# A change to a kernel

A Trainium2 kernel in Tile for eight cores. Each change is traced through the code before it is run; then its result is given, and at the end why.

## The inputs

From the reference program:

~~~python
kernel_name = 'mk_recurrent_d1_jaxref_r8_742706'
~~~

The reference program's inputs, by name, type and shape, before any split over the cores:

~~~text
L0_attn_hidden_states: bfloat16 [4, 512, 256]
L0_attn_in_proj_w: bfloat16 [1344, 256]
L0_attn_conv_w: bfloat16 [768, 4]
L0_attn_conv_b: bfloat16 [768]
L0_attn_dt_bias: bfloat16 [64]
L0_attn_A_log: bfloat16 [64]
L0_attn_D: bfloat16 [64]
L0_attn_norm_w: bfloat16 [512]
L0_attn_out_proj_w: bfloat16 [256, 512]
L0_ffn_w_gate_up: bfloat16 [2048, 256]
L0_ffn_w_proj: bfloat16 [256, 1024]
~~~

## The kernel

This version passes the check below.

~~~python
import numpy as np
import ml_dtypes
import concourse.bass as bass
from concourse import mybir
BF = mybir.dt.bfloat16
F32 = mybir.dt.float32
ACT = mybir.ActivationFunctionType
OP = mybir.AluOpType
AX = mybir.AxisListType
G8 = [list(range(8))]
A8 = ("core_a", "core_b", "hbm")
def input_shard_spec():
    return {
        "L0_attn_hidden_states": (("core_a", "core_b"), None, None),
        "L0_ffn_w_gate_up": (A8, None),
        "L0_ffn_w_proj": (None, A8),
    }
LV = (64, 32, 16, 8, 4, 2)
def _decay_masks():
    k = np.arange(128)[:, None]
    s = np.arange(128)[None, :]
    c = [k > s]
    for m in LV[1:]:
        c.append((k > s) & (s % (2 * m) < m) & (k < 2 * m * (s // (2 * m)) + m))
    c.append((k == s + 1) & (s % 2 == 0))
    r = []
    for m in LV:
        t = np.arange(128)
        t = t[t % (2 * m) >= m][None, :]
        r.append((k >= 2 * m * (t // (2 * m)) + m) & (k <= t))
    r.append(k <= s)
    return np.concatenate(c + r, 1).astype(ml_dtypes.bfloat16)
def _pair_masks():
    s = np.arange(128)[:, None]
    t = np.arange(128)[None, :]
    c = [(s == t)]
    for m in LV[1:] + (1,):
        c.append((s // (2 * m) == t // (2 * m)) & (s % (2 * m) < m) & (t % (2 * m) >= m))
    return np.concatenate(c, 1).astype(ml_dtypes.bfloat16)
def kernel(tc, ins, outs):
    nc = tc.nc
    x_d = ins["L0_attn_hidden_states"]
    win_d = ins["L0_attn_in_proj_w"]
    cw_d = ins["L0_attn_conv_w"]
    cb_d = ins["L0_attn_conv_b"]
    out = outs[0]
    dm_d = nc.inline_tensor(_decay_masks(), name="dm_tab")
    pm_np = _pair_masks()
    pm_d = nc.inline_tensor(np.ascontiguousarray(pm_np[:, 128:]), name="pm_tab")
    id_np = np.concatenate([pm_np[:, :128], np.zeros((128, 1)), np.ones((128, 1))], 1).astype(ml_dtypes.bfloat16)
    id_d = nc.inline_tensor(id_np, name="id_tab")
    with tc.sbuf_pool(name="sb", bufs=1) as sb, tc.psum_pool(name="ps", bufs=4) as pp:
        def T(shape, dt, name):
            return sb.tile(shape, dt, name=name)
        def PS(shape=(128, 512), dt=F32, tag="pt"):
            return pp.tile(list(shape), dt, name=tag, tag=tag)
        wall = T([128, 8, 512], BF, "wall")
        wpj = T([128, 8, 256], BF, "wpj")
        Sall = T([128, 8, 512], BF, "Sall")
        oall = [T([128, 8, 256], BF, f"oall{b}") for b in range(2)]
        with tc.manual_schedule():
            def load_w(eng, dst, g, q):
                eng.dma_start(
                    out=dst[64 * q:64 * q + 64, :, :],
                    in_=win_d[512 * g:512 * g + 512, :].rearrange("(h k q) d -> q h k d", k=4, q=2)[q],
                )
            xt = T([128, 4, 256], BF, "xt")
            nc.sync.dma_start(out=xt[:], in_=x_d[0].rearrange("(b p) d -> p b d", p=128))
            nc.scalar.preload_act_table_set("natural_log_exp_and_others")
            cwx = T([128, 4, 4], BF, "cwx")
            cwB = T([128, 2, 4], BF, "cwB")
            idt = T([128, 130], BF, "idt")
            nc.scalar.dma_start(out=idt[:], in_=id_d[:, :])
            winB = T([64, 5, 256], BF, "winB")
            winX = T([128, 4, 256], BF, "winX")
            winG = T([128, 4, 256], BF, "winG")
            nc.sync.dma_start(out=winB[:], in_=win_d[1024:1344, :].rearrange("(k p) d -> p k d", p=64))
            for q in range(2):
                nc.scalar.dma_start(out=cwx[64 * q:64 * q + 64], in_=cw_d[0:512, :].rearrange("(h k q) i -> q h k i", k=4, q=2)[q])
            load_w(nc.sync, winX, 1, 0)
            load_w(nc.gpsimd, winX, 1, 1)
            nc.gpsimd.dma_start(out=cwB[:], in_=cw_d[512:768, :].rearrange("(k p) i -> p k i", p=128))
            alog = T([128, 64], BF, "alog")
            nc.gpsimd.dma_start(out=alog[:], in_=ins["L0_attn_A_log"][:].unsqueeze(0).broadcast_to([128, 64]))
            dtb = T([1, 64], BF, "dtb")
            nc.gpsimd.dma_start(out=dtb[:], in_=ins["L0_attn_dt_bias"][:].unsqueeze(0))
            cbr = T([1, 768], BF, "cbr")
            nc.gpsimd.dma_start(out=cbr[:], in_=cb_d[:].unsqueeze(0))
            load_w(nc.sync, winG, 0, 0)
            load_w(nc.sync, winG, 0, 1)
            fw = T([128, 12, 64], BF, "fw")
            nc.sync.dma_start(out=fw[:, 0:8, :], in_=ins["L0_ffn_w_gate_up"].rearrange("(r p) (g e) -> p r g e", p=128, e=64))
            nc.sync.dma_start(out=fw[:, 8:12, :], in_=ins["L0_ffn_w_proj"].rearrange("(r p) (g e) -> p r g e", p=128, e=64))
            dm = T([128, 1408], BF, "dm")
            nc.sync.dma_start(out=dm[:], in_=dm_d[:, :])
            dsk = T([128, 64], BF, "dsk")
            nc.gpsimd.dma_start(out=dsk[:], in_=ins["L0_attn_D"][:].unsqueeze(0).broadcast_to([128, 64]))
            wout = T([128, 2, 512], BF, "wout")
            nc.sync.dma_start(out=wout[:], in_=ins["L0_attn_out_proj_w"].rearrange("(r p) c -> p r c", p=128))
            pm = T([128, 768], BF, "pm")
            nc.sync.dma_start(out=pm[:], in_=pm_d[:, :])
            nw = T([128, 512], BF, "nw")
            nc.gpsimd.dma_start(out=nw[:], in_=ins["L0_attn_norm_w"][:].unsqueeze(0).broadcast_to([128, 512]))
            with tc.collective(replica_groups=G8, shared_outs=[wall[:], wpj[:], Sall[:], oall[0][:], oall[1][:]], sems=6) as cc:
                _body(nc, tc, sb, T, PS, cc, locals())
def _body(nc, tc, sb, T, PS, cc, L):
    (xt, idt, winB, winX, winG, cwx, cwB, dtb, alog, cbr, dm, fw, dsk, pm, wout, nw, wall, wpj, Sall, oall, out) = (
        L[n] for n in "xt idt winB winX winG cwx cwB dtb alog cbr dm fw dsk pm wout nw wall wpj Sall oall out".split())
    sem_w, sem_p, sem_s, *sem_o = cc.sems
    V, P, A = nc.vector, nc.gpsimd, nc.scalar
    ident = idt[:, 0:128]
    def bc(ap, n):
        return ap.unsqueeze(1).broadcast_to([128, n, 64])
    def ph(ap):
        return ap.rearrange("s b (p h) -> s b p h", h=64)
    def ph1(ap):
        return ap.rearrange("s (p h) -> s p h", h=64)
    def wb(w2):
        return w2.unsqueeze(2).broadcast_to([128, 2, 8, 64])
    ep = T([128, 4], F32, "ep")
    V.memset(ep[:, 0:1], 1e-5)
    V.memset(ep[:, 1:2], float(np.finfo(np.float32).eps))
    mh = T([128, 2], F32, "mh")
    V.memset(mh[:], -0.5)
    ones = T([128, 256], BF, "ones")
    V.memset(ones[:], 1.0)
    def warm(n, tag="pt"):
        pwm = PS(tag=tag)
        for _ in range(n):
            nc.tensor.matmul(pwm[:, 0:256], lhsT=ones[:, 0:128], rhs=ones[:], start=True, stop=True)
    warm(14)
    pid_v = V.partition_id()
    half_v = pid_v % 2
    prv = nc.s_assert_within(pid_v - half_v, 0, 7)
    own = [nc.s_assert_within(half_v * 2 + b, 0, 3) for b in range(2)]
    st = T([128, 3, 6], F32, "st")
    mv = T([128, 3, 2], F32, "mv")
    def xown(b):
        return xt[:, bass.ds(own[b], 1), :].rearrange("p a d -> p (a d)") if b < 2 else xt[:, 1, :]
    for b in range(3):
        V.bn_stats(out=st[:, b, :], in_=xown(b))
    for b in range(3):
        V.bn_aggr(out=mv[:, b, :], in_=st[:, b, :])
    cwf = T([128, 6, 4], F32, "cwf")
    dgB = T([128, 2, 4, 128], BF, "dgB")
    dgX = [T([128, 4, 128], BF, f"dgX{k}") for k in range(4)]
    def diag(eng, k, i):
        o = dgB[:, k - 4, i, :] if k >= 4 else dgX[k][:, i, :]
        eng.tensor_scalar(out=o, in0=ident, scalar1=cwf[:, k, i:i + 1], scalar2=None, op0=OP.mult)
    rl = T([128, 3], F32, "rl")
    rs = T([128, 3], F32, "rs")
    A.activation(out=rl[:], in_=mv[:, :, 1], func=ACT.Ln, bias=ep[:, 0:1])
    A.activation(out=rs[:], in_=rl[:], func=ACT.Exp, scale=-0.5)
    flag = T([128, 1], F32, "flag")
    V.tensor_copy(flag[:], idt[:, bass.ds(128 + half_v, 1)])
    P.tensor_copy(cwf[:, 0:4], cwx[:])
    V.tensor_copy(cwf[:, 4:6], cwB[:])
    for i in range(2):
        diag(V, 5, i)
    xn = T([128, 3, 256], BF, "xn")
    rsh = T([128, 1], F32, "rsh")
    V.tensor_tensor(out=rsh[:], in0=rs[:, 2:3], in1=flag[:], op=OP.mult)
    for b in range(3):
        V.tensor_scalar(out=xn[:, b, :], in0=xown(b), scalar1=mv[:, b, 0:1], scalar2=rsh[:] if b == 2 else rs[:, b:b + 1], op0=OP.subtract, op1=OP.mult)
    for k, i in ((5, 2), (5, 3)):
        diag(V, k, i)
    for k in (3, 2):
        for i in range(4):
            diag(P, k, i)
    winT = T([128, 2, 512], BF, "winT")
    wgT = T([128, 2, 512], BF, "wgT")
    winBT = T([128, 2, 320], BF, "winBT")
    xnT = T([128, 2, 260], BF, "xnT")
    def copy(eng, out, in_):
        if eng is A:
            A.copy(out=out, in_=in_)
        else:
            eng.tensor_copy(out, in_)
    def w_tr(src, m, n, tag="pt"):
        pt = PS((128, 2, 512), BF, tag)
        for k in range(n):
            for kd in range(2):
                nc.tensor.transpose(pt[:, kd, m * k:m * k + m], src[:, k, kd * 128:kd * 128 + 128], ident[0:m, 0:m])
        return pt
    ptB = w_tr(winB, 64, 5)
    A.copy(out=winBT[:], in_=ptB[:, :, 0:320])
    ptX = w_tr(winX, 128, 4)
    pz = PS((128, 2, 64), tag="py")
    pbc = PS((128, 2, 256), tag="py")
    for j in range(2):
        nc.tensor.matmul(pbc[:, j, :], lhsT=cbr[0:1, 512 + 128 * j:640 + 128 * j], rhs=ones[0:1, :], start=j == 0, stop=False)
    pt = PS((128, 2, 512), BF)
    for b in range(2):
        for kd in range(2):
            nc.tensor.transpose(pt[:, kd, b * 128:b * 128 + 128], xn[:, b, kd * 128:kd * 128 + 128], ident)
    for kd in range(2):
        nc.tensor.transpose(pt[:, kd, 256:288], xn[96:128, 2, kd * 128:kd * 128 + 128], ident[96:128, 96:128])
    nc.tensor.matmul(pz[:], lhsT=ones[0:1, 0:128], rhs=dtb[0:1, :].unsqueeze(1).broadcast_to([1, 2, 64]), start=True, stop=False)
    V.tensor_copy(xnT[:, :, 4:260], pt[:, :, 0:256])
    V.tensor_copy(xnT[:, :, 1:4], pt[:, :, 285:288])
    A.copy(out=winT[:], in_=ptX[:])
    pcx = []
    for b in range(2):
        px = PS(tag="py")
        nc.tensor.matmul(px[:], lhsT=ones[0:1, 0:128], rhs=cbr[0:1, 0:512].rearrange("o (h p) -> o p h", p=8), start=True, stop=False)
        pcx.append(px)
    eA = T([128, 64], F32, "eA")
    A.activation(out=eA[:], in_=alog[:], func=ACT.Exp)
    for k, i in ((4, 0), (4, 1), (4, 2), (4, 3)):
        diag(V, k, i)
    for b in range(2):
        for kd in range(2):
            nc.tensor.matmul(pz[:, b, :], lhsT=xnT[:, kd, 4 + 128 * b:132 + 128 * b], rhs=winBT[:, kd, 256:320], start=False, stop=b == 1 and kd == 1)
    az = T([128, 2, 64], F32, "az")
    A.activation(out=az[:], in_=pz[:], func=ACT.Abs)
    ez = T([128, 2, 64], F32, "ez")
    A.activation(out=ez[:], in_=az[:], func=ACT.Exp, scale=-1.0)
    lz = T([128, 2, 64], F32, "lz")
    A.activation(out=lz[:], in_=ez[:], func=ACT.Ln, bias=1.0)
    xbB = T([128, 2, 260], BF, "xbB")
    xbX = T([128, 4, 260], BF, "xbX")
    pxk = {}
    def proj(k):
        px = pxk[k] = PS()
        for kd in range(2):
            lhsT = winBT[:, kd, 128 * (k - 4):128 * (k - 3)] if k >= 4 else winT[:, kd, 128 * k:128 * k + 128]
            nc.tensor.matmul(px[:, 0:259], lhsT=lhsT, rhs=xnT[:, kd, 1:260], start=kd == 0, stop=kd == 1)
    def proj_out(k, eng):
        copy(eng, xbB[:, k - 4, 1:260] if k >= 4 else xbX[:, k, 1:260], pxk[k][:, 0:259])
    proj(5)
    proj(4)
    for k in range(4):
        proj(k)
    proj_out(5, V)
    for k in range(4):
        proj_out(k, A)
    dtf = T([128, 2, 64], F32, "dtf")
    dt = T([128, 2, 64], BF, "dt")
    dA = T([128, 2, 2, 64], BF, "dA")
    proj_out(4, V)
    V.scalar_tensor_tensor(out=dtf[:], in0=pz[:], scalar=0.0, in1=lz[:], op0=OP.max, op1=OP.add)
    for q in range(2):
        V.scalar_tensor_tensor(out=dA[:, :, q, :], in0=dtf[:], scalar=-1.0, in1=bc(eA[:], 2), op0=OP.mult, op1=OP.mult)
    P.tensor_copy(dt[:], dtf[:])
    wop = T([128, 2, 512], BF, "wop")
    def wop_part(r):
        P.tensor_tensor(out=wop[:, r, :].rearrange("m (p h) -> m p h", h=64), in0=wout[:, r, :].rearrange("m (h p) -> m p h", p=8), in1=nw[:].rearrange("m (h p) -> m p h", p=8), op=OP.mult)
    for r in range(2):
        wop_part(r)
    dA2 = dA[:, :, 0, :]
    wE = T([128, 2, 2, 64], BF, "wE")
    wL = T([128, 7, 2, 64], BF, "wL")
    sfx = dm[:, 0:128]
    pw = PS((128, 4, 128))
    nc.tensor.matmul(pw[:, 0, 0:64], lhsT=sfx, rhs=dA[:, 0, 0, :], start=True, stop=False)
    nc.tensor.matmul(pw[:, 0, 0:64], lhsT=ones[:, 0:128], rhs=dA[:, 1, 0, :], start=False, stop=True)
    nc.tensor.matmul(pw[:, 0, 64:128], lhsT=sfx, rhs=dA[:, 1, 0, :], start=True, stop=True)
    nc.tensor.matmul(pw[:, 1, 0:64], lhsT=sfx, rhs=dA[:, 0, 0, :], start=True, stop=True)
    nc.tensor.matmul(pw[:, 1, 64:128], lhsT=ones[:, 0:128], rhs=dA[:, 0, 0, :], start=True, stop=True)
    nc.tensor.matmul(pw[:, 2, :], lhsT=dm[0:64, 0:128], rhs=dA[0:64, :, 0, :], start=True, stop=True)
    nc.tensor.matmul(pw[:, 3, :], lhsT=dm[:, 128:256], rhs=dA2, start=True, stop=True)
    pw2 = PS((128, 4, 128))
    for j in range(4):
        nc.tensor.matmul(pw2[:, j, :], lhsT=dm[:, 128 * (j + 2):128 * (j + 3)], rhs=dA2, start=True, stop=True)
    pw3 = PS((128, 4, 128))
    nc.tensor.matmul(pw3[:, 0, :], lhsT=dm[:, 768:896], rhs=dA2, start=True, stop=True)
    pwt = []
    for b in range(2):
        p_ = PS(tag=("pt", "py")[b])
        nc.tensor.matmul(p_[:], lhsT=dA[:, b].rearrange("k q h -> k (q h)"), rhs=dm[:, 896:1408], start=True, stop=True)
        pwt.append(p_)
    A.activation(out=wE[:], in_=pw[:, 0:2, :].rearrange("p i (b h) -> p i b h", b=2), func=ACT.Exp)
    A.activation(out=wL[:, 0:2], in_=pw[:, 2:4, :].rearrange("p i (b h) -> p i b h", b=2), func=ACT.Exp)
    A.activation(out=wL[:, 2:6], in_=pw2[:].rearrange("p i (b h) -> p i b h", b=2), func=ACT.Exp)
    A.activation(out=wL[:, 6], in_=pw3[:, 0, :].rearrange("p (b h) -> p b h", b=2), func=ACT.Exp)
    wT = []
    for b in range(2):
        w_ = T([128, 512], BF, f"wT{b}")
        A.activation(out=w_[:], in_=pwt[b][:], func=ACT.Exp)
        wT.append(w_)
    A.preload_act_table_set("silu_and_others")
    MAGIC = 12582912.0
    absum = T([128, 12], F32, "absum")
    scb = T([128, 12], BF, "scb")
    rsc = T([128, 12], F32, "rsc")
    qr = T([128, 12, 64], BF, "qr")
    qw = T([128, 12, 64], BF, "qw")
    V.tensor_reduce(out=absum[:], in_=fw[:], axis=AX.X, op=OP.add, apply_absolute_value=True)
    for i in range(4):
        diag(V, 0, i)
    V.tensor_scalar(out=scb[:], in0=absum[:], scalar1=1.0 / 64, scalar2=1e-8, op0=OP.mult, op1=OP.max)
    diag(V, 1, 0)
    V.reciprocal(out=rsc[:], in_=scb[:])
    diag(V, 1, 1)
    V.tensor_tensor(out=qr[:], in0=fw[:], in1=rsc[:].unsqueeze(2).broadcast_to([128, 12, 64]), op=OP.mult)
    diag(V, 1, 2)
    V.tensor_scalar(out=qr[:], in0=qr[:], scalar1=-1.0, scalar2=1.0, op0=OP.max, op1=OP.min)
    diag(V, 1, 3)
    V.tensor_scalar(out=qr[:], in0=qr[:], scalar1=MAGIC, scalar2=-MAGIC, op0=OP.add, op1=OP.add)
    V.tensor_tensor(out=qw[:], in0=qr[:], in1=scb[:].unsqueeze(2).broadcast_to([128, 12, 64]), op=OP.mult)
    BC = T([128, 2, 256], BF, "BC")
    BT, CT = BC[:, 0, :], BC[:, 1, :]
    for j in (1, 0):
        for i in range(4):
            nc.tensor.matmul(pbc[:, j, :], lhsT=dgB[:, j, i, :], rhs=xbB[:, j, 1 + i:257 + i], start=False, stop=i == 3 and j == 0)
    xs = T([128, 2, 512], BF, "xs")
    for b in range(2):
        for k in (3, 2, 0, 1):
            for i in range(4):
                nc.tensor.matmul(pcx[b][:, 128 * k:128 * k + 128], lhsT=xbX[:, k, 1 + i + 128 * b:129 + i + 128 * b], rhs=dgX[k][:, i, :], start=False, stop=k == 1 and i == 3)
    A.activation(out=BC[:], in_=pbc[:], func=ACT.Silu)
    for b in range(2):
        A.activation(out=xs[:, b, :], in_=pcx[b][:], func=ACT.Silu)
    pb = PS((128, 2, 128), BF)
    for c in range(2):
        nc.tensor.transpose(pb[:, c, :], BT[:, 128 * c:128 * c + 128], ident)
    pg = PS((128, 4, 128))
    nc.tensor.matmul(pg[:, 0:2, :], lhsT=BT[:, 0:128], rhs=CT, start=True, stop=True)
    nc.tensor.matmul(pg[:, 2, :], lhsT=BT[:, 128:256], rhs=CT[:, 128:256], start=True, stop=True)
    ptq = PS((128, 8, 128), BF)
    qf = qw[:].rearrange("p g e -> p (g e)")
    for kd in range(2):
        for r in range(2):
            nc.tensor.transpose(ptq[:, kd * 2 + r, :], qf[:, r * 256 + kd * 128:r * 256 + kd * 128 + 128], ident)
    for r in range(2):
        nc.tensor.transpose(ptq[:, 4 + r, :], qf[:, 512 + r * 128:640 + r * 128], ident)
    ptG = w_tr(winG, 128, 4)
    warm(4, "py")
    Bt = T([128, 2, 128], BF, "Bt")
    xdt = T([128, 2, 512], BF, "xdt")
    XE = T([128, 2, 512], BF, "XE")
    Gs = T([128, 3, 128], BF, "Gs")
    Dx = T([128, 2, 512], BF, "Dx")
    A.copy(out=Bt[:], in_=pb[:])
    qs = T([128, 768], BF, "qs")
    A.copy(out=qs[:], in_=ptq[:, 0:6, :].rearrange("p a b -> p (a b)"))
    A.copy(out=Gs[:], in_=pg[:, 0:3, :])
    for b in range(2):
        V.tensor_tensor(out=ph1(xdt[:, b, :]), in0=ph1(xs[:, b, :]), in1=bc(dt[:, b, :], 8), op=OP.mult)
    Xe = T([128, 512], BF, "Xe")
    P.tensor_tensor(out=ph1(Xe[:]), in0=ph1(xdt[:, 0, :]), in1=bc(wE[:, 1, 0], 8), op=OP.mult)
    i_w = cc.remote_dma_broadcast_einops(wall[:], qs[:, 0:512], remote_sem=sem_w, repeat="R p f -> S p R f")
    A.copy(out=wgT[:], in_=ptG[:])
    woT = T([128, 4, 256], BF, "woT")
    pwo = PS((128, 4, 256), BF, "py")
    for r in range(2):
        for k in range(4):
            nc.tensor.transpose(pwo[:, k, r * 128:r * 128 + 128], wop[:, r, 128 * k:128 * k + 128], ident)
    sg = T([128, 4, 256], BF, "sg")
    pgts = []
    for k2 in range(2):
        pgt = PS((128, 2, 256), tag="py")
        for k in range(2):
            for kd in range(2):
                nc.tensor.matmul(pgt[:, k, :], lhsT=wgT[:, kd, 256 * k2 + 128 * k:256 * k2 + 128 * k + 128], rhs=xnT[:, kd, 4:260], start=kd == 0, stop=kd == 1)
        pgts.append(pgt)
    def gate(k2):
        A.activation(out=sg[:, 2 * k2:2 * k2 + 2, :], in_=pgts[k2][:], func=ACT.Silu)
    GM = [T([128, 6, 128], BF, f"GM{b}") for b in range(2)]
    gd = T([128, 2], F32, "gd")
    wD = T([128, 2, 64], BF, "wD")
    junk = T([128, 4, 128], BF, "junk")
    def gmask(eng, b):
        eng.tensor_tensor(out=GM[b][:], in0=Gs[:, 2 * b, :].unsqueeze(1).broadcast_to([128, 6, 128]), in1=pm[:].rearrange("s (m t) -> s m t", t=128), op=OP.mult)
    X = [T([128, 2, 512], BF, f"X{j}") for j in range(7)]
    def build(j, eng):
        eng.tensor_tensor(out=ph(X[j][:]), in0=ph(xdt[:]), in1=wb(wL[:, j]), op=OP.mult)
    build(6, P)
    build(0, V)
    gmask(V, 0)
    build(1, V)
    gmask(V, 1)
    build(2, V)
    build(3, V)
    for b in range(2):
        V.tensor_tensor(out=ph1(XE[:, b, :]), in0=ph1(xdt[:, b, :]), in1=bc(wE[:, 0, b, :], 8), op=OP.mult)
    def tsel(ap, m):
        return ap.rearrange("p k (n j) -> p k n j", j=2 * m)[:, :, :, m:2 * m]
    tt = {}
    def level_pair(j2, b):
        pj = PS((128, 2, 4, 64))
        for i in range(2):
            j = 2 * j2 + i
            m = LV[j]
            for k in range(4):
                if j == 0:
                    nc.tensor.matmul(pj[:, i, k, :], lhsT=X[0][0:64, b, 128 * k:128 * k + 128], rhs=Gs[0:64, 2 * b, 64:128], start=True, stop=True)
                else:
                    rhs = GM[b][:, j - 1, :].rearrange("s (n j) -> s n j", j=2 * m)[:, :, m:2 * m]
                    nc.tensor.matmul(pj[:, i, k, :].rearrange("c (n j) -> c n j", j=m), lhsT=X[j][:, b, 128 * k:128 * k + 128], rhs=rhs, start=True, stop=True)
        ev = sb.tile([128, 2, 4, 64], BF, name="ev", bufs=4)
        A.copy(out=ev[:], in_=pj[:])
        return ev
    def scale_pair(j2, b, ev):
        t_ = T([128, 2, 4, 64], BF, f"tt{j2}{b}")
        V.tensor_tensor(out=t_[:], in0=ev[:], in1=wT[b][:, 128 * j2:128 * j2 + 128].rearrange("c (i t) -> c i t", i=2).unsqueeze(2).broadcast_to([128, 2, 4, 64]), op=OP.mult)
        tt[j2, b] = t_
    hT = T([128, 8, 256], BF, "hT")
    hsq = T([128, 8, 256], BF, "hsq")
    def ffn(b, mm):
        tk = slice(128 * b, 128 * b + 128)
        pgu = PS((128, 4, 128))
        for i, src in enumerate((mm, 4 + mm)):
            for j in range(2):
                for kd in range(2):
                    nc.tensor.matmul(pgu[:, 2 * i + j, :], lhsT=wall[:, src, kd * 256 + j * 128:kd * 256 + j * 128 + 128], rhs=xnT[:, kd, 4 + 128 * b:132 + 128 * b], start=kd == 0, stop=kd == 1)
        u = sb.tile([128, 2, 128], BF, name="u", bufs=3)
        A.activation(out=u[:], in_=pgu[:, 0:2, :], func=ACT.Silu)
        h_ = hT[:, 2 * mm:2 * mm + 2, tk]
        V.tensor_tensor(out=h_, in0=u[:], in1=pgu[:, 2:4, :], op=OP.mult)
        (V if (b, mm) == (1, 3) else P).tensor_tensor(out=hsq[:, 2 * mm:2 * mm + 2, tk], in0=h_, in1=h_, op=OP.mult)
    pys = {}
    def y_first(b):
        py = pys[b] = PS((128, 4, 128), tag="py")
        for k in range(4):
            ck = slice(128 * k, 128 * k + 128)
            nc.tensor.matmul(py[:, k, :], lhsT=Dx[:, b, ck], rhs=ident, start=k == 0, stop=False)
            nc.tensor.matmul(py[:, k, :].rearrange("c (n j) -> c n j", j=2)[:, :, 1], lhsT=X[6][:, b, ck], rhs=GM[b][:, 5, :].rearrange("s (n j) -> s n j", j=2)[:, :, 1], start=False, stop=False)
    def y_add(j2, b):
        for j in (2 * j2, 2 * j2 + 1):
            nc.tensor.matmul(tsel(pys[b][:], LV[j]), lhsT=ident, rhs=tt[j2, b][:, j % 2].rearrange("c k (n j) -> c k n j", j=LV[j]), start=False, stop=False)
    gate(0)
    ev00 = level_pair(0, 0)
    ev01 = level_pair(0, 1)
    scale_pair(0, 0, ev00)
    scale_pair(0, 1, ev01)
    ev10 = level_pair(1, 0)
    ev11 = level_pair(1, 1)
    psS = PS()
    for b in range(2):
        nc.tensor.matmul(psS[:], lhsT=Bt[:, b, :], rhs=XE[:, b, :], start=b == 0, stop=b == 1)
    Ss = T([128, 512], BF, "Ss")
    A.copy(out=Ss[:], in_=psS[:])
    i_s = cc.remote_dma_broadcast_einops(Sall[:], Ss[:], remote_sem=sem_s, repeat="R p f -> S p R f")
    i_p = cc.remote_dma_broadcast_einops(wpj[:], qs[:, 512:768], remote_sem=sem_p, repeat="R p f -> S p R f")
    cc.wait_inc(sem_w, i_w, acquire=[wall[:]])
    cc.wait_inc(sem_s, i_s, acquire=[Sall[:]])
    cc.wait_inc(sem_p, i_p, acquire=[wpj[:]])
    build(4, V)
    build(5, V)
    for b in range(2):
        V.tensor_tensor_reduce(out=junk[:, b, :], in0=Gs[:, 2 * b, :], in1=ident, scale=1.0, scalar=0.0, op0=OP.mult, op1=OP.add, accum_out=gd[:, b:b + 1])
    for b in range(2):
        V.scalar_tensor_tensor(out=wD[:, b, :], in0=dt[:, b, :], scalar=gd[:, b:b + 1], in1=dsk[:], op0=OP.mult, op1=OP.add)
        P.tensor_tensor(out=ph1(Dx[:, b, :]), in0=ph1(xs[:, b, :]), in1=bc(wD[:, b, :], 8), op=OP.mult)
    scale_pair(1, 0, ev10)
    scale_pair(1, 1, ev11)
    ffn(0, 0)
    ffn(0, 1)
    gate(1)
    ev20 = level_pair(2, 0)
    ev21 = level_pair(2, 1)
    scale_pair(2, 0, ev20)
    scale_pair(2, 1, ev21)
    ffn(0, 2)
    ffn(0, 3)
    A.copy(out=woT[:], in_=pwo[:])
    Sp = T([128, 2, 512], BF, "Sp")
    V.tensor_scalar(out=Sp[:, 0, :], in0=Sall[:, bass.ds(prv, 1), :].rearrange("p a f -> p (a f)"), scalar1=flag[:, 0:1], scalar2=None, op0=OP.mult)
    y_first(0)
    for j2 in range(3):
        y_add(j2, 0)
    ffn(1, 0)
    V.tensor_tensor(out=ph1(Sp[:, 1, :]), in0=ph1(Sp[:, 0, :]), in1=bc(wE[:, 1, 1], 8), op=OP.mult)
    t0, hgs, pos, t1s = [], [], [], []
    vv = T([128, 4], F32, "vv")
    iv = T([128, 4], F32, "iv")
    gg = T([128, 2, 256], F32, "gg")
    def prev_y(b):
        p0 = PS((128, 4, 128))
        for k in range(4):
            ck = slice(128 * k, 128 * k + 128)
            nc.tensor.matmul(p0[:, k, :], lhsT=Sp[:, b, ck], rhs=CT[:, 128 * b:128 * b + 128], start=True, stop=b == 0)
            if b == 1:
                nc.tensor.matmul(p0[:, k, :], lhsT=Xe[:, ck], rhs=Gs[:, 1, :], start=False, stop=True)
        t_ = T([128, 4, 128], BF, f"t0{b}")
        V.tensor_tensor(out=t_[:], in0=p0[:], in1=wT[b][:, 384:512].unsqueeze(1).broadcast_to([128, 4, 128]), op=OP.mult)
        t0.append(t_)
    def y_out(b):
        nc.tensor.matmul(pys[b][:], lhsT=ident, rhs=t0[b][:], start=False, stop=True)
        hg = T([128, 4, 128], BF, f"hg{b}")
        V.tensor_tensor(out=hg[:], in0=pys[b][:], in1=sg[:, :, 128 * b:128 * b + 128], op=OP.mult)
        hgs.append(hg)
    pf = [PS((128, 2, 256), tag="py") for b in range(2)]
    def down(b, ms):
        for m in ms:
            nc.tensor.matmul(pf[b][:, 0, :], lhsT=hT[:, m, 128 * b:128 * b + 128], rhs=wpj[:, m, :], start=m == 0, stop=m == 7)
    def power(i):
        P.tensor_tensor(out=iv[:, i:i + 1], in0=vv[:, i:i + 1], in1=mh[:, 0:1], op=OP.pow)
    def ffn_norm(b):
        pq = PS((128, 2, 256))
        for m in range(8):
            nc.tensor.matmul(pq[:, 0, 0:1], lhsT=hsq[:, m, 128 * b:128 * b + 128], rhs=ones[:, 0:1], start=m == 0, stop=m == 7)
        V.tensor_scalar(out=vv[:, b:b + 1], in0=pq[:, 0, 0:1], scalar1=1.0 / 1024, scalar2=float(np.finfo(np.float32).eps), op0=OP.mult, op1=OP.add)
        power(b)
    def y_norm(b):
        pgr = PS((128, 4, 128))
        for k in range(4):
            nc.tensor.matmul(pgr[:, 0, :], lhsT=hgs[b][:, k, :], rhs=hgs[b][:, k, :], start=k == 0, stop=k == 3)
        V.tensor_tensor_reduce(out=junk[:, 2 + b, :], in0=pgr[:, 0, :], in1=ident, scale=1.0 / 512, scalar=1e-5, op0=OP.mult, op1=OP.add, accum_out=vv[:, 2 + b:3 + b])
        power(2 + b)
    def y_proj(b):
        po = PS((128, 2, 256))
        for k in range(4):
            nc.tensor.matmul(po[:, 0, :], lhsT=hgs[b][:, k, :], rhs=woT[:, k, :], start=k == 0, stop=k == 3)
        pos.append(po)
    def ffn_out(b):
        A.activation(out=gg[:, b, :], in_=pf[b][:, 0, :], func=ACT.Silu, scale=iv[:, b:b + 1])
    def finish(b):
        t1 = T([128, 256], F32, f"t1{b}")
        V.tensor_tensor(out=t1[:], in0=pos[b][:, 0, :], in1=gg[:, b, :], op=OP.mult)
        o_t = T([128, 256], BF, f"o_t{b}")
        V.scalar_tensor_tensor(out=o_t[:], in0=t1[:], scalar=iv[:, 2 + b:3 + b], in1=xown(b), op0=OP.mult, op1=OP.add)
        n = 1 + b
        for h in range(n):
            rows = slice(128 // n * h, 128 // n * (h + 1))
            i_o = cc.remote_dma_broadcast_einops(oall[b][rows], o_t[rows], remote_sem=sem_o[b + h], repeat="R p f -> S p R f")
            cc.wait_inc(sem_o[b + h], i_o, acquire=[oall[b][rows]])
            nc.sync.dma_start(out=out.rearrange("b (h t p) d -> p t (b h) d", p=128, t=2, h=2)[rows, b], in_=oall[b][rows])
    ffn(1, 1)
    prev_y(0)
    down(0, range(8))
    y_out(0)
    ffn_norm(0)
    ffn_out(0)
    ffn(1, 2)
    y_norm(0)
    y_proj(0)
    ffn(1, 3)
    y_first(1)
    for j2 in range(3):
        y_add(j2, 1)
    prev_y(1)
    finish(0)
    down(1, range(8))
    ffn_norm(1)
    y_out(1)
    ffn_out(1)
    y_norm(1)
    y_proj(1)
    finish(1)
~~~

## The check

Each version is built for the chip and then run in the instruction-level simulator with its race detector on. The run must end, and the outputs must be finite and agree with the reference within bounds. A version can fail by a data race, a semaphore race, a deadlock, NaN or inf, wrong values, a read of memory that it has not written, or a refusal by the build. The simulator fills memory that was never written with NaN and refuses most reads of bytes that still belong to an earlier tile. Tile gives a tile its slot at its first write; tiles of one tag take their slots in the order in which the code first writes them, while other ready work may be reordered; a deadlock over slots is found when the kernel is built. The race detector takes semaphore waits and drains, with what follows from them, as order. Queue order serves between TensorE's matmuls and transposes, except in the row-tile case below; on another engine it does not order a compute instruction's write after an earlier compute instruction's read, whatever the distance. It also counts as data races, when nothing orders them, two engines on one PSUM bank and 32-partition quadrant, reads included; two matmuls from different row tiles of one tiling mode into one bank and quadrant; and two Pool instructions in which different Q7 cores both read or both write the same 16 partitions, the cores being counted from each operand's start partition. A wait on an engine's compute instruction covers its earlier compute instructions. Most reads of SBUF or PSUM bytes last written under another tensor's name are refused, padding included.

## Change 1, to the kernel above

~~~diff
--- before.py
+++ after.py
@@ -324,6 +324,11 @@
             nc.tensor.transpose(ptq[:, kd * 2 + r, :], qf[:, r * 256 + kd * 128:r * 256 + kd * 128 + 128], ident)
     for r in range(2):
         nc.tensor.transpose(ptq[:, 4 + r, :], qf[:, 512 + r * 128:640 + r * 128], ident)
+    bc_ = T([128, 256], BF, "bc_")
+    P.tensor_tensor(out=bc_[:], in0=BT, in1=CT, op=OP.mult)
+    for b in range(2):
+        nc.tensor.matmul(pg[:, 3, b:b + 1], lhsT=bc_[:, 128 * b:128 * b + 128], rhs=ones[:, 0:1], start=True, stop=True)
+    gd = T([128, 2], F32, "gd")
     ptG = w_tr(winG, 128, 4)
     warm(4, "py")
     Bt = T([128, 2, 128], BF, "Bt")
@@ -335,6 +340,7 @@
     qs = T([128, 768], BF, "qs")
     A.copy(out=qs[:], in_=ptq[:, 0:6, :].rearrange("p a b -> p (a b)"))
     A.copy(out=Gs[:], in_=pg[:, 0:3, :])
+    A.copy(out=gd[:], in_=pg[:, 3, 0:2])
     for b in range(2):
         V.tensor_tensor(out=ph1(xdt[:, b, :]), in0=ph1(xs[:, b, :]), in1=bc(dt[:, b, :], 8), op=OP.mult)
     Xe = T([128, 512], BF, "Xe")
@@ -357,7 +363,6 @@
     def gate(k2):
         A.activation(out=sg[:, 2 * k2:2 * k2 + 2, :], in_=pgts[k2][:], func=ACT.Silu)
     GM = [T([128, 6, 128], BF, f"GM{b}") for b in range(2)]
-    gd = T([128, 2], F32, "gd")
     wD = T([128, 2, 64], BF, "wD")
     junk = T([128, 4, 128], BF, "junk")
     def gmask(eng, b):
@@ -429,24 +434,23 @@
     psS = PS()
     for b in range(2):
         nc.tensor.matmul(psS[:], lhsT=Bt[:, b, :], rhs=XE[:, b, :], start=b == 0, stop=b == 1)
+    for b in range(2):
+        P.scalar_tensor_tensor(out=wD[:, b, :], in0=dt[:, b, :], scalar=gd[:, b:b + 1], in1=dsk[:], op0=OP.mult, op1=OP.add)
+    P.tensor_tensor(out=ph1(Dx[:, 0, :]), in0=ph1(xs[:, 0, :]), in1=bc(wD[:, 0, :], 8), op=OP.mult)
     Ss = T([128, 512], BF, "Ss")
     A.copy(out=Ss[:], in_=psS[:])
     i_s = cc.remote_dma_broadcast_einops(Sall[:], Ss[:], remote_sem=sem_s, repeat="R p f -> S p R f")
     i_p = cc.remote_dma_broadcast_einops(wpj[:], qs[:, 512:768], remote_sem=sem_p, repeat="R p f -> S p R f")
+    P.tensor_tensor(out=ph1(Dx[:, 1, :]), in0=ph1(xs[:, 1, :]), in1=bc(wD[:, 1, :], 8), op=OP.mult)
     cc.wait_inc(sem_w, i_w, acquire=[wall[:]])
     cc.wait_inc(sem_s, i_s, acquire=[Sall[:]])
     cc.wait_inc(sem_p, i_p, acquire=[wpj[:]])
     build(4, V)
     build(5, V)
-    for b in range(2):
-        V.tensor_tensor_reduce(out=junk[:, b, :], in0=Gs[:, 2 * b, :], in1=ident, scale=1.0, scalar=0.0, op0=OP.mult, op1=OP.add, accum_out=gd[:, b:b + 1])
-    for b in range(2):
-        V.scalar_tensor_tensor(out=wD[:, b, :], in0=dt[:, b, :], scalar=gd[:, b:b + 1], in1=dsk[:], op0=OP.mult, op1=OP.add)
-        P.tensor_tensor(out=ph1(Dx[:, b, :]), in0=ph1(xs[:, b, :]), in1=bc(wD[:, b, :], 8), op=OP.mult)
+    ffn(0, 0)
+    ffn(0, 1)
     scale_pair(1, 0, ev10)
     scale_pair(1, 1, ev11)
-    ffn(0, 0)
-    ffn(0, 1)
     gate(1)
     ev20 = level_pair(2, 0)
     ev21 = level_pair(2, 1)
@@ -460,8 +464,8 @@
     y_first(0)
     for j2 in range(3):
         y_add(j2, 0)
+    V.tensor_tensor(out=ph1(Sp[:, 1, :]), in0=ph1(Sp[:, 0, :]), in1=bc(wE[:, 1, 1], 8), op=OP.mult)
     ffn(1, 0)
-    V.tensor_tensor(out=ph1(Sp[:, 1, :]), in0=ph1(Sp[:, 0, :]), in1=bc(wE[:, 1, 1], 8), op=OP.mult)
     t0, hgs, pos, t1s = [], [], [], []
     vv = T([128, 4], F32, "vv")
     iv = T([128, 4], F32, "iv")
@@ -517,24 +521,25 @@
             i_o = cc.remote_dma_broadcast_einops(oall[b][rows], o_t[rows], remote_sem=sem_o[b + h], repeat="R p f -> S p R f")
             cc.wait_inc(sem_o[b + h], i_o, acquire=[oall[b][rows]])
             nc.sync.dma_start(out=out.rearrange("b (h t p) d -> p t (b h) d", p=128, t=2, h=2)[rows, b], in_=oall[b][rows])
+    prev_y(0)
     ffn(1, 1)
-    prev_y(0)
+    prev_y(1)
     down(0, range(8))
     y_out(0)
     ffn_norm(0)
-    ffn_out(0)
     ffn(1, 2)
     y_norm(0)
     y_proj(0)
     ffn(1, 3)
+    ffn_out(0)
     y_first(1)
     for j2 in range(3):
         y_add(j2, 1)
-    prev_y(1)
+    y_out(1)
     finish(0)
-    down(1, range(8))
+    down(1, range(6))
     ffn_norm(1)
-    y_out(1)
+    down(1, (6, 7))
     ffn_out(1)
     y_norm(1)
     y_proj(1)
~~~

### Trace

1. Hunks in order.
 - Hunk 1 adds SBUF tile `bc_` [128,256] bf16, a Pool product of `BT` and `CT`, and two one-column matmuls into `pg[:, 3, b:b + 1]`. `gd` is created earlier.
 - Hunk 2 adds `A.copy(out=gd[:], in_=pg[:, 3, 0:2])`.
 - Hunk 3 drops the later creation of `gd`.
 - Hunk 4 moves `wD` to Pool and both `Dx` products ahead of the three `cc.wait_inc` calls. It drops the reductions into `junk[:, 0:2]` and puts `ffn(0, 0)` and `ffn(0, 1)` before `scale_pair(1, ...)`.
 - Hunk 5 puts the `Sp[:, 1, :]` product before `ffn(1, 0)`.
 - Hunk 6 reorders the tail: `prev_y(1)` early, `ffn_out(0)` late, `y_out(1)` before `finish(0)`, and `down(1, ...)` in two parts around `ffn_norm(1)`.

2. Does the new `gd` hold the same quantity? The old one was the diagonal of `Gs[:, 2 * b, :]`, which is the sum over channel n of B[n,t]·C[n,t] within block b. Slot 0 of `pg` has `BT[:, 0:128]` against the first 128 columns of `CT`, and slot 2 has both second halves. The new `lhsT=bc_[:, 128 * b:128 * b + 128]` has K = 128 channels and M = 128 tokens. Against a column of ones it gives [128 tokens, 1]. For b = 0 tokens 0–127 land in column 0, for b = 1 tokens 128–255 in column 1. The value agrees; the rounding moves from the finished sum to each product, both bf16, with the sum now in fp32.

3. Are `BT` and `CT` written before Pool reads them? `A.activation(out=BC[:], in_=pbc[:], func=ACT.Silu)` writes all of `BC` [128,2,256] above the hunk. Both operands are in SBUF, which Pool can reach. The output is a full write of `bc_`, and `ones[:, 0:1]` was set by `V.memset(ones[:], 1.0)`.

4. Does a fresh `start=True` in the bank of `pg` harm what is there? `pg` is 4·128·4 = 2048 bytes, one bank. Its three earlier regions come from matmuls with start and stop both set, so no group is open. The PSUM page of the Trainium skill says that such a matmul clears bits over the bank and leaves the data. For b = 1 the clear also hits column 0 of slot 3, but nothing accumulates there afterwards. Columns 2–127 of slot 3 stay unwritten; the copy takes only `0:2`.

5. Could TensorE write `pg` while ScalarE reads the same bank? The reads are the `Gs` copy and the new `gd` copy, both placed after the two matmuls. Each depends on the bank's writes, and Tile derives those waits for a bank. Both readers are on ScalarE, so no second reading engine appears.

6. Can the longer life of `pg` close a cycle over the four `pt` slots? First writes run `pb`, `pg`, `ptq`, `ptG`, then the `pj` tiles. TensorE now waits for `bc_` before the `ptG` transposes. Pool reaches `bc_` after its diagonals, the `dt` copy and two `wop_part` products. Those need `cwf`, `dtf`, `wout` and `nw`, and none needs a later TensorE instruction. ScalarE then releases `pb`, `ptq`, `pg` and `ptG` by copies in that order. The first `pj` takes the slot of `pb`. No cycle.

7. Are the moved Pool operands legal? `P.scalar_tensor_tensor` takes `dt` and `dsk` in bf16, `gd[:, b:b + 1]` as an fp32 [128,1] scalar, and writes `wD` in bf16. All are SBUF tiles from partition 0. The Trainium skill does not list this instruction for Pool by name; it bars only PSUM operands there, and none is in PSUM since `gd` is the evacuated copy. This remains the least supported line. The kernel's own Pool work elsewhere is `tensor_tensor`, `tensor_scalar` and copies.

8. Who writes the inputs of `wD` and `Dx`? `dt` comes from `P.tensor_copy(dt[:], dtf[:])`, `dsk` from a load, `gd` from hunk 2, and `xs` from the Silu loop. Does the read of `wD` after its write on Pool cross Q7 cores? Every operand starts at partition 0 and spans 128, so core k touches 16k to 16k+15 in each instruction. Tile sees the dependency as well.

9. Do Pool products around the collective calls hold anything back? They wait on local data only: `gd` needs `pg`, which needs `bc_`. The sends of `Ss` and `qs` do not feed them. Thus, even if the issuing queue is Pool's, every core reaches its sends. Increments, waits, `sem_w`, `sem_s`, `sem_p` and acquired buffers keep their pairing and relative order. The removed reductions carried no semaphore call.

10. `ffn` before `scale_pair(1, ...)`: `ev` has 4 slots, held by ev00, ev01, ev10, ev11. The first two are released by the level 0 scaling and the last two by `scale_pair(1, ...)`, still ahead of `level_pair(2, 0)`. The `pgu` tiles follow `psS` in tag `pt`; earlier `pj` tiles are released by ScalarE copies that need no `scale_pair(1, ...)`. `u` has 3 slots, released by VectorE's product straight after. `wall` is acquired by the wait above. No cycle here either.

11. `Sp[:, 1, :]` reads `Sp[:, 0, :]`, written by the `V.tensor_scalar` above, and `wE[:, 1, 1]`, long ready. It needs nothing from `ffn(1, 0)`.

12. Tail, tag `pt`: p0(0), pgu(1,1), p0(1), pq(0), pgu(1,2), pgr(0), po(0), pgu(1,3). The fifth needs p0(0), released by the `t0` product; the sixth pgu(1,1); the seventh p0(1); the eighth pq(0). VectorE meets those readers in that order. Only po(0) lasts, until `finish(0)`, and no new `pt` tile is written between pgu(1,3) and `finish(0)`. Afterwards pq(1), pgr(1) and po(1) reuse slots of released tiles.

13. Tag `py`: pwo, pgt0, pgt1, pys0, then pf0, pys1, pf1. The last three take the slots of pwo and the two gate tiles, released by the `woT` copy before `y_first(0)` and by `gate(0)` and `gate(1)`. Holding pf0 until the later `ffn_out(0)` blocks none of them.

14. Are lists and values ready? `t0` gets b = 0 then b = 1, so `t0[1]` exists at `y_out(1)`. `hgs` is appended in order 0, 1. `ffn_out(0)` reads `iv[:, 0:1]` after `power(0)` and writes `gg[:, 0, :]` before `finish(0)`. `y_out(1)` follows `y_first(1)` and three `y_add` calls, and closes that group with stop.

15. Does splitting `down(1, ...)` break its sum? `range(6)` starts with m = 0 and start set; the trips 6 and 7 have start clear, and m = 7 sets stop. Between them `ffn_norm(1)` writes `pq`, another tag and another live bank. Its `start=m == 0` therefore clears no bits of `pf[1]`. `ffn_out(1)` comes after m = 7 and after `power(1)`.

16. Space grows by `bc_`, 512 bytes per partition. `junk[:, 0:2]` is no longer written, yet only `junk[:, 2 + b, :]` is used, as output.

17. Weighing: no failing schedule was found in order, slots, semaphores or values. The residual risk is the build's view of `P.scalar_tensor_tensor`. The riskiest new access is the ScalarE read of `pg[:, 3, 0:2]`, closed by the two completed matmuls with `start=True, stop=True` above it. The forecast is that the version should pass.

Verdict before the run: it passes the check (chance of passing: 83 in 100).

### Result

The version was refused by the build.

~~~text
ValueError: I-556: Engine Pool is invalid for TensorScalarPtr instruction. Must be DVE. A scalar_tensor_tensor runs only on the Vector engine (DVE), and the compiler refuses the program. Use nc.vector.scalar_tensor_tensor
~~~

## Trying a fix

Step 7 named this line as least supported but passed it. I-556 refuses Pool for TensorScalarPtr, here `P.scalar_tensor_tensor` writing `wD`, which hunk 4 moved from `V`. VectorE must issue it; its new place can stay. No other `P.scalar_tensor_tensor` is printed, so both `Dx` products remain on Pool.

~~~diff
--- before.py
+++ after.py
@@ -436,5 +436,5 @@
         nc.tensor.matmul(psS[:], lhsT=Bt[:, b, :], rhs=XE[:, b, :], start=b == 0, stop=b == 1)
     for b in range(2):
-        P.scalar_tensor_tensor(out=wD[:, b, :], in0=dt[:, b, :], scalar=gd[:, b:b + 1], in1=dsk[:], op0=OP.mult, op1=OP.add)
+        V.scalar_tensor_tensor(out=wD[:, b, :], in0=dt[:, b, :], scalar=gd[:, b:b + 1], in1=dsk[:], op0=OP.mult, op1=OP.add)
     P.tensor_tensor(out=ph1(Dx[:, 0, :]), in0=ph1(xs[:, 0, :]), in1=bc(wD[:, 0, :], 8), op=OP.mult)
     Ss = T([128, 512], BF, "Ss")
~~~

VectorE ran this instruction on the same operands before the change, so I-556 should not return. In its new place it waits for `dt`, `gd` and `dsk`, none of which needs a later VectorE instruction or a received buffer. Pool then waits for `wD` before both `Dx` products, closing no cycle. No tile or byte is added. The remaining risk is a fault in the reordered tail or in the bank of `pg` that the refusal hid. Chance of passing: 88 in 100.

The patched version passed the check.

The run confirms that the refusal is gone and the rest of change 1 passes with it; no hunk was tested alone, and the patched version was not run on a chip. The patch cures the fault. It gives up the move of `wD` to Pool. A Pool `tensor_scalar` by `gd`, then a Pool `tensor_tensor` adding `dsk`, is another place to mend.

## Why change 1 failed

The deciding rule comes from the build's message: a `scalar_tensor_tensor` must be issued on the Vector engine. The engine alone is enough for this refusal, and the message names no operand's memory, dtype or shape. The Trainium skill's GPSIMD page bars PSUM operands there, which is a separate rule and was kept. Before the change the operation was issued through `nc.vector`, so the rule was met.

On a chip. The build refuses this version, so no program exists and nothing reaches a chip.

The trace in hindsight. Step 7 quoted the right call and did not settle it. It tested operand memory, dtype and start partition, and left legality on the engine itself open. Step 17 named this as the residual risk, yet the forecast stayed at a pass.

The printed code gave a warning without proof. Every `scalar_tensor_tensor` in the passing kernel is on `V`: `dtf`, `dA`, `wD` and `o_t`. Change 1 is the first to put this operation on `P`.

The patched version keeps the order of steps 12 to 15, and no slot fault showed there.

To carry over. When a change moves a `scalar_tensor_tensor` from `nc.vector` to any other engine, check that the operation exists on the new engine before checking its operands: the build accepts it only on Vector. A first use of an operation on an engine, where every other use in the kernel is elsewhere, should weigh against a pass.
